# A change to a kernel

A Trainium2 kernel in Tile for eight cores. Each change is traced through the code before it is run; then its result is given, and at the end why.

## The inputs

From the reference program:

~~~python
kernel_name = 'mk_seq_postln_d1_jaxref_r8_02c4b4'
_drawn_inputs = setup_float32
def setup_float32(seed: int=0):
    np.random.seed(seed)
    _w = jnp.asarray
    def _L0_attn_setup():
        import jax, jax.numpy as jnp
        import numpy as np
        DIM = 128
        HEADS = 16
        DIM_HEAD = DIM // HEADS
        LATENT = DIM // 4
        SCALE = DIM_HEAD ** (-0.5)
        key = jax.random.key(0)
        ks = jax.random.split(key, 8)
        B, S = (2, 256)
        init = lambda k, shape, fan_in: jax.random.normal(k, shape, jnp.float32) * fan_in ** (-0.5)
        return {'x': jax.random.normal(ks[0], (B, S, DIM), jnp.float32), 'Wq': init(ks[1], (DIM, DIM), DIM), 'bq': jnp.zeros((DIM,), jnp.float32), 'Wl': init(ks[2], (DIM, LATENT), DIM), 'bl': jnp.zeros((LATENT,), jnp.float32), 'Wk': init(ks[3], (LATENT, DIM), LATENT), 'bk': jnp.zeros((DIM,), jnp.float32), 'Wv': init(ks[4], (LATENT, DIM), LATENT), 'bv': jnp.zeros((DIM,), jnp.float32), 'Wo': init(ks[5], (DIM, DIM), DIM), 'bo': jnp.zeros((DIM,), jnp.float32)}
    _L0_attn_in = _L0_attn_setup()
    def _L0_ffn_setup():
        import jax, jax.numpy as jnp
        import numpy as np
        B, L, H, E, FF, C = (4, 256, 128, 8, 512, 2)
        key = jax.random.key(0)
        ks = jax.random.split(key, 6)
        s = 0.02
        return {'x': jax.random.normal(ks[0], (B, L, H), dtype=jnp.float32), 'Wg': jax.random.normal(ks[1], (H, E), dtype=jnp.float32) * s, 'W1': jax.random.normal(ks[2], (E, H, FF), dtype=jnp.float32) * s, 'b1': jnp.zeros((E, FF), dtype=jnp.float32), 'W2': jax.random.normal(ks[3], (E, FF, H), dtype=jnp.float32) * s, 'b2': jnp.zeros((E, H), dtype=jnp.float32)}
    _L0_ffn_in = _L0_ffn_setup()
    _d = {'L0_attn_x': _L0_attn_in['x'], 'L0_attn_Wq': _L0_attn_in['Wq'], 'L0_attn_bq': _L0_attn_in['bq'], 'L0_attn_Wl': _L0_attn_in['Wl'], 'L0_attn_bl': _L0_attn_in['bl'], 'L0_attn_Wk': _L0_attn_in['Wk'], 'L0_attn_bk': _L0_attn_in['bk'], 'L0_attn_Wv': _L0_attn_in['Wv'], 'L0_attn_bv': _L0_attn_in['bv'], 'L0_attn_Wo': _L0_attn_in['Wo'], 'L0_attn_bo': _L0_attn_in['bo'], 'L0_ffn_Wg': _L0_ffn_in['Wg'], 'L0_ffn_W1': _L0_ffn_in['W1'], 'L0_ffn_b1': _L0_ffn_in['b1'], 'L0_ffn_W2': _L0_ffn_in['W2'], 'L0_ffn_b2': _L0_ffn_in['b2']}
    _x0 = _d['L0_attn_x']
    _d['L0_attn_x'] = jax.random.normal(jax.random.fold_in(jax.random.key(0), 1), (16, 256, 128), dtype=_x0.dtype)
    del _x0
    return _d
def setup_float32(seed=0):
    import zlib
    import numpy as np
    out = dict(_drawn_inputs(seed))
    spreads = {'L0_attn_bq': (0.0, 0.436),
     'L0_attn_bl': (0.0, 0.1),
     'L0_attn_bk': (0.0, 0.8),
     'L0_attn_bv': (0.0, 0.1),
     'L0_attn_bo': (0.0, 0.1),
     'L0_ffn_b1': (0.0, 0.427),
     'L0_ffn_b2': (0.0, 0.1)}
    factors = {}
    for name, (base, spread) in spreads.items():
        noise = np.random.default_rng([zlib.crc32(name.encode()), seed]).standard_normal(out[name].shape)
        drawn = base * np.exp(spread * noise) if base else spread * noise
        out[name] = jnp.asarray(drawn.astype(out[name].dtype))
    for name, factor in factors.items():
        out[name] = (out[name] * factor).astype(out[name].dtype)
    return out
def setup_inputs():
    return {k: jnp.asarray(v).astype(jnp.bfloat16) for k, v in setup_float32(0).items()}
~~~

## The kernel

This version passes the check below. Parts that the changes do not touch are left out, as marked.

~~~python
import numpy as np
import ml_dtypes
import concourse.bass as bass
from concourse import mybir
from concourse.libnrt import CoreAddress, get_dma_mask_from_physical, logical_to_physical_core_id
BF16 = mybir.dt.bfloat16
FP16 = mybir.dt.float16
F32 = mybir.dt.float32
ALU = mybir.AluOpType
ACTF = mybir.ActivationFunctionType
AX = mybir.AxisListType
ET = mybir.EngineType
DIM = 128
NH = 16
DH = 8
LAT = 32
E = 8
FF = 512
K_SEL = 1024
EPS = 1e-5
SCALE = DH ** -0.5
NCAND = 16
SAFE = 72.0
NITER = 6
GROUPS = [list(range(8))]
def input_shard_spec():
    return {"L0_attn_x": (("core_a", "core_b", "hbm"), None, None)}
# ... lines 28 to 44 left out
def kernel(tc, ins, outs):
# ... lines 46 to 52 left out
    NCF = cf_np.shape[1]
    with tc.sbuf_pool(name="w", bufs=1) as wp, tc.sbuf_pool(name="work", bufs=4) as kp, \
            tc.psum_pool(name="small", bufs=1) as smp, tc.manual_schedule(engines={ET.PE, ET.Activation, ET.DVE, ET.Pool, ET.SP}):
        a2a_in = wp.tile([128, 512], F32, name="a2a_in")
        a2a_out = wp.tile([128, 512], F32, name="a2a_out")
        tau_all = wp.tile([128, 8, 1], F32, name="tau_all")
        o_mine = [wp.tile([128, 2, 128], BF16, name=f"o_mine{b}") for b in range(2)]
        o_all = [wp.tile([128, 8, 256], BF16, name=f"o_all{b}") for b in range(2)]
        with tc.collective(replica_groups=GROUPS, shared_outs=[a2a_out[:], tau_all[:], o_all[0][:], o_all[1][:]],
                           sems=4) as cc:
            s_a2a, s_tau, *s_out = cc.sems
            x_sb = wp.tile([128, 4, 128], BF16, name="x_sb")
            identt = wp.tile([128, 128], BF16, name="identt")
            ident = identt[:]
            heads = wp.tile([128, 128], BF16, name="heads")
            hm = wp.tile([128, NH], F32, name="hm")
            vmask = wp.tile([128, 4], F32, name="vmask")
            wl = wp.tile([128, 128], BF16, name="wl")
            wq = wp.tile([128, 128], BF16, name="wq")
            wk = wp.tile([128, 128], BF16, name="wk")
            wv = wp.tile([128, 128], BF16, name="wv")
            bl = wp.tile([128, 1], BF16, name="bl")
            bq = wp.tile([128, 1], BF16, name="bq")
            bo = wp.tile([128, 128], BF16, name="bo")
            wo = wp.tile([128, 128], BF16, name="wo")
            cf = wp.tile([128, NCF], F32, name="cf")
            m16 = wp.tile([128, NCAND], FP16, name="m16")
            wg = wp.tile([128, E], BF16, name="wg")
            wg0 = wp.tile([128, E], BF16, name="wg0")
            w1 = wp.tile([128, E, FF], BF16, name="w1")
            w10 = wp.tile([128, E, FF], BF16, name="w10")
            w2 = wp.tile([128, E, 4, 128], BF16, name="w2")
            b2z = wp.tile([128, 4, 128], BF16, name="b2z")
            dum = wp.tile([1, 8], F32, name="dum")
            onesb = wp.tile([128, 128], BF16, name="onesb")
            km = wp.tile([128, 2, 4, 256], BF16, name="km")
# ... lines 89 to 100 left out
            def xload(eng, b):
                eng.dma_start(out=x_sb[:, 2 * b:2 * b + 2, :], in_=x_d[b].rearrange("(p i) d -> p i d", i=2))
# ... lines 103 to 121 left out
            gbh = wp.tile([128, 128], BF16, name="gbh")
            gb = wp.tile([128, 4, E], F32, name="gb")
            mhalf = wp.tile([128, 4], F32, name="mhalf")
            half = wp.tile([128, 1], F32, name="half")
            latT = wp.tile([128, 512], BF16, name="latT")
            vaug = wp.tile([128, 4, NH, DH + 1], BF16, name="vaug")
            ht = wp.tile([128, 4, 128], BF16, name="ht")
# ... lines 129 to 146 left out
            for g in range(2):
                es = slice(4 * g, 4 * g + 4)
                nc.sync.dma_start(out=w1[1:128, es, :], in_=W1[es, 1:128, :].rearrange("e h f -> h e f"))
                nc.sync.dma_start(out=w10[1:128, es, :],
                                  in_=W1[es, 0:1, :].rearrange("e h f -> h e f").broadcast_to([127, 4, FF]))
            for g in range(2):
                es = slice(4 * g, 4 * g + 4)
# ... lines 154 to 156 left out
            xT = wp.tile([128, 512], BF16, name="xT")
            qT = wp.tile([128, 512], BF16, name="qT")
            qm = wp.tile([128, 2, 4, 256], BF16, name="qm")
            h_sb = wp.tile([128, 4, 128], BF16, name="h_sb")
            hT = wp.tile([128, 4, 128], BF16, name="hT")
            def tok(b):
                return slice(b * 256, (b + 1) * 256)
            def warm(n, tag):
                w_ps = smp.tile([128, 128], F32, name="w_ps", tag=tag)
                for _ in range(n):
                    nc.tensor.matmul(w_ps[:], lhsT=onesb[:], rhs=onesb[:], start=True, stop=True)
            def proj_x(b, tag):
                t_ps = smp.tile([128, 256], BF16, name="t_ps", tag=tag)
                for i in range(2):
                    nc.tensor.transpose(t_ps[:, i * 128:(i + 1) * 128], x_sb[:, 2 * b + i, :], ident)
                nc.vector.tensor_copy(xT[:, tok(b)], t_ps[:])
            def proj_lat(b, tag):
                lat_ps = smp.tile([128, 256], F32, name="lat_ps", tag=tag)
                nc.tensor.matmul(lat_ps[:], lhsT=wl[:], rhs=xT[:, tok(b)], start=True, stop=True)
                nc.vector.tensor_scalar(latT[:, tok(b)], lat_ps[:], bl[:], None, op0=ALU.add)
            def mul_q(b, dst):
                nc.tensor.matmul(dst, lhsT=wq[:], rhs=xT[:, tok(b)], start=True, stop=True)
            def proj_q(b, dst, eng):
                if eng is nc.scalar:
                    nc.scalar.activation(qT[:, tok(b)], dst, ACTF.Identity, bias=bq[:])
                else:
                    nc.vector.tensor_scalar(qT[:, tok(b)], dst, bq[:], None, op0=ALU.add)
            def proj_k(b, dst):
                nc.tensor.matmul(dst, lhsT=wk[:], rhs=latT[:, tok(b)], start=True, stop=True)
            def rows_k(b, src, r, eng):
                rows = slice(32 * r, 32 * r + 32)
                if eng is nc.scalar:
                    nc.scalar.copy(km[rows, b, r, :], src[rows, :])
                else:
                    nc.vector.tensor_copy(km[rows, b, r, :], src[rows, :])
            def mask_q(b, v):
                nc.vector.tensor_scalar(qm[:, b, v, :], qT[:, tok(b)], vmask[:, v:v + 1], None, op0=ALU.mult)
            def proj_v(b, tag):
                v_ps = smp.tile([128, 2, 128], F32, name="v_ps", tag=tag)
                for i in range(2):
                    t = 2 * b + i
                    nc.tensor.matmul(v_ps[:, i, :], lhsT=latT[:, t * 128:(t + 1) * 128], rhs=wv[:],
                                     start=True, stop=True)
                nc.vector.tensor_copy(vaug[:, 2 * b:2 * b + 2, :, 0:DH],
                                      v_ps[:].rearrange("p t (h d) -> p t h d", h=NH))
            UNITS = [(b, jb, rp, vp) for b in range(2) for rp in range(2) for vp in range(2) for jb in range(2)]
            s_tiles, p_tiles, pvs = {}, {}, {}
            def scores(g):
                b, jb, rp, vp = UNITS[g]
                s_ps = bigp.tile([128, 2, 2, 256], F32, name="s_ps", tag="bg")
                s_tiles[g] = s_ps
                for ri in range(2):
                    nc.tensor.matmul(s_ps[:, ri], lhsT=km[:, b, 2 * rp + ri, jb * 128:(jb + 1) * 128],
                                     rhs=qm[:, b, 2 * vp:2 * vp + 2, :], start=True, stop=True)
            def expo(g):
                pt = kp.tile([128, 2, 2, 256], BF16, name="pt")
                p_tiles[g] = pt
                nc.scalar.activation(pt[:], s_tiles.pop(g)[:], ACTF.Exp, scale=SCALE)
            def pvmul(g):
# ... lines 216 to 218 left out
                if first:
                    pvs[b] = smp.tile([128, 2, NH, DH + 1], F32, name="pv", tag="B" if b == 0 else "A")
                pv, pt = pvs[b], p_tiles.pop(g)
                for ri in range(2):
                    for vi in range(2):
                        h = 4 * (2 * rp + ri) + 2 * vp + vi
                        for ib in range(2):
                            nc.tensor.matmul(pv[:, ib, h, :], lhsT=pt[:, ri, vi, ib * 128:(ib + 1) * 128],
                                             rhs=vaug[:, blk, h, :], start=first, stop=(jb == 1),
                                             skip_group_check=True)
                            first = False
            ats, ys, mvs, rss, bnd_ps = {}, {}, {}, {}, {}
            at_all = wp.tile([128, 2, 2, 128], BF16, name="at_all")
            def att_norm(b, rp, n=1):
                pv, H2 = pvs[b], n * NH // 2
                hs = slice(rp * NH // 2, rp * NH // 2 + H2)
                rec = kp.tile([128, 2, H2], F32, name="rec")
                nc.vector.reciprocal(rec[:], pv[:, :, hs, DH])
                nc.vector.tensor_tensor(at_all[:, b].rearrange("p i (h d) -> p i h d", h=NH)[:, :, hs, :],
                                        pv[:, :, hs, 0:DH],
                                        rec[:].unsqueeze(3).broadcast_to([128, 2, H2, DH]), op=ALU.mult)
            def att_res(b, tag):
                yx = smp.tile([128, 260], F32, name="y_ps", tag=tag)
                bnd_ps[b] = yx
                y_ps = yx[:, 0:256].rearrange("p (i d) -> p i d", i=2)
                ys[b] = y_ps
                for i in range(2):
                    nc.tensor.matmul(y_ps[:, i, :], lhsT=ident, rhs=x_sb[:, 2 * b + i, :], start=(i == 0), stop=False,
                                     skip_group_check=True)
                    nc.tensor.matmul(y_ps[:, i, :], lhsT=onesb[:], rhs=bo[:], start=False, stop=False,
                                     skip_group_check=True)
            def att_T(b, tag):
                aT_ps = smp.tile([128, 2, 128], BF16, name="aT_ps", tag=tag)
                for i in range(2):
                    nc.tensor.transpose(aT_ps[:, i, :], at_all[:, b, i, :], ident)
                aT = kp.tile([128, 2, 128], BF16, name="aT")
                nc.vector.tensor_copy(aT[:], aT_ps[:])
                ats[b] = aT
            def att_out(b):
                aT = ats.pop(b)
                for i in range(2):
                    nc.tensor.matmul(ys[b][:, i, :], lhsT=aT[:, i, :], rhs=wo[:], start=False, stop=True,
                                     skip_group_check=True)
            def ln_stats(src, key):
                st = kp.tile([128, 2, 6], F32, name="st")
                mv = kp.tile([128, 2, 2], F32, name="mv")
                for i in range(2):
                    nc.vector.bn_stats(st[:, i, :], src[:, i, :])
                for i in range(2):
                    nc.vector.bn_aggr(mv[:, i, :], st[:, i, :])
                ve = kp.tile([128, 2], F32, name="ve")
                nc.vector.tensor_scalar(ve[:], mv[:, :, 1], EPS, None, op0=ALU.add)
                rs = kp.tile([128, 2], F32, name="rs")
                nc.gpsimd.tensor_tensor(rs[:], ve[:], mhalf[:, 0:2], op=ALU.pow)
                mvs[key], rss[key] = mv, rs
            def att_ht(b):
                for i in range(2):
                    nc.vector.tensor_scalar(ht[:, 2 * b + i, 1:128], ys[b][:, i, 1:128], mvs[b][:, i, 0:1],
                                            rss[b][:, i:i + 1], op0=ALU.subtract, op1=ALU.mult)
            def att_h(b):
                for i in range(2):
                    nc.vector.tensor_scalar(h_sb[:, 2 * b + i, :], ys[b][:, i, :], mvs[b][:, i, 0:1],
                                            rss[b][:, i:i + 1], op0=ALU.subtract, op1=ALU.mult)
            def ht_T(b, tag):
                hT_ps = smp.tile([128, 2, 128], BF16, name="hT_ps", tag=tag)
                for i in range(2):
                    nc.tensor.transpose(hT_ps[:, i, :], ht[:, 2 * b + i, :], ident)
                nc.vector.tensor_copy(hT[:, 2 * b:2 * b + 2, :], hT_ps[:])
            hTf = hT[:].rearrange("p t k -> p (t k)")
            def logits(b, tag):
                l_ps = smp.tile([128, 256], F32, name="l_ps", tag=tag)
                nc.tensor.matmul(l_ps[:], lhsT=wgr[:].rearrange("p e c -> p (e c)"), rhs=hTf[:, tok(b)],
                                 start=True, stop=True)
                nc.vector.tensor_copy(a2a_in[:, tok(b)], l_ps[:])
            lt = wp.tile([128, 4, E], F32, name="lt")
            lts = {}
            def logits_T(t):
                if t == 0:
                    lts[0] = smp.tile([128, 4, E], F32, name="lt_ps", tag="A")
                nc.tensor.matmul(lts[0][:, t, :], lhsT=a2a_in[:, t * 128:(t + 1) * 128],
                                 rhs=identf.rearrange("p (e c) -> p e c", c=NCAND)[:, :, 0],
                                 start=True, stop=True)
                if t == 3:
                    nc.vector.tensor_copy(lt[:], lts[0][:])
            wgp = wp.tile([128, E], BF16, name="wgp")
            wgr = wp.tile([128, E, NCAND], BF16, name="wgr")
            w1p = wp.tile([128, E, FF], BF16, name="w1p")
            sq = wp.tile([128, E], BF16, name="sq")
            bnd2 = wp.tile([128, 1], F32, name="bnd2")
            bnd = wp.tile([128, 1], F32, name="bnd")
            off = wp.tile([128, 1 + NITER], F32, name="off")
            stp = wp.tile([128, NITER, NCAND + 1], F32, name="stp")
            def prep_gate():
                nc.vector.tensor_sub(wgp[:], wg[:], wg0[:])
                nc.vector.tensor_copy(wgr[:], wgp[:].unsqueeze(2).broadcast_to([128, E, NCAND]))
                nc.vector.tensor_mul(sq[:], wg[:], wg[:])
            def prep_norm(tag):
                nrm_ps = smp.tile([128, E], F32, name="nrm_ps", tag=tag)
                nc.tensor.matmul(nrm_ps[:], lhsT=onesb[:], rhs=sq[:], start=True, stop=True)
                nc.vector.tensor_reduce(bnd2[:], nrm_ps[:], axis=AX.X, op=ALU.max)
                nc.vector.tensor_scalar(bnd2[:], bnd2[:], 128.0 * 1.05, 1e-12, op0=ALU.mult, op1=ALU.add)
                nc.gpsimd.tensor_tensor(bnd[:], bnd2[:], half[:], op=ALU.pow)
            def prep_steps():
                nc.vector.tensor_scalar(off[:], cf[:, C0:C1], bnd[:], None, op0=ALU.mult)
                nc.vector.tensor_scalar(stp[:, :, 0:NCAND], cf[:, C1:C2].rearrange("p (i c) -> p i c", c=NCAND),
                                        bnd[:], None, op0=ALU.mult)
            def prep_w1(e):
                nc.gpsimd.tensor_sub(w1p[:, e, :], w1[:, e, :], w10[:, e, :])
            FU = [(b, e) for b in range(2) for e in range(E)]
            u_tiles, h_tiles, y2s = {}, {}, {}
            ysb = wp.tile([128, E, 4, 128], BF16, name="ysb")
            def ffn1(f, half_):
                b, e = FU[f]
                if half_ == 0:
                    u_tiles[f] = fp.tile([128, 4, 256], F32, name="u_ps", tag="u")
                for c in (2 * half_, 2 * half_ + 1):
                    nc.tensor.matmul(u_tiles[f][:, c, :], lhsT=w1p[:, e, c * 128:(c + 1) * 128], rhs=hTf[:, tok(b)],
                                     start=True, stop=True)
            def gelu(f):
                hid = kp.tile([128, 4, 256], BF16, name="hid")
                h_tiles[f] = hid
                nc.scalar.activation(hid[:], u_tiles.pop(f)[:], ACTF.Gelu)
            def ffn2(f, i):
                b, e = FU[f]
                if i == 0:
                    y2s[f] = fp.tile([128, 2, 128], F32, name="y2", tag="y2")
                hid = h_tiles[f]
                for c in range(4):
                    nc.tensor.matmul(y2s[f][:, i, :], lhsT=hid[:, c, i * 128:(i + 1) * 128], rhs=w2[:, e, c, :],
                                     start=(c == 0), stop=(c == 3))
            def ffn_ev(f):
                b, e = FU[f]
                y2 = y2s.pop(f)
                if f in GATED:
                    for i in range(2):
                        nc.scalar.activation(ysb[:, e, 2 * b + i, :], y2[:, i, :], ACTF.Copy,
                                             scale=gb[:, 2 * b + i, e:e + 1])
                elif f % 4 == 3:
                    nc.scalar.copy(ysb[:, e, 2 * b:2 * b + 2, :], y2[:])
                else:
                    nc.vector.tensor_copy(ysb[:, e, 2 * b:2 * b + 2, :], y2[:])
            cmp = wp.tile([128, 512], FP16, name="cmp")
            srch = {}
            def search_init():
                n_ps = smp.tile([128, NCAND + 1], F32, name="n_ps", tag="B")
                nc.vector.memset(n_ps[:, NCAND:NCAND + 1], 1e9)
                srch["n"] = n_ps
                srch["cand"] = off[:, 0:1]
            def search_count(it):
                cnt = kp.tile([128, 1], FP16, name="cnt")
                with nc.allow_low_precision(reason="counts up to 512 are exact in fp16"):
                    nc.vector.tensor_scalar(cmp[:], a2a_out[:], srch["cand"], 0.0, op0=ALU.is_ge, op1=ALU.add,
                                            accum_out=cnt[:])
                srch["cnt"] = cnt
                nc.vector.tensor_add(stp[:, it, NCAND:NCAND + 1], srch["cand"], off[:, it + 1:it + 2])
            def search_sum(it):
                nc.tensor.matmul(srch["n"][:, 0:NCAND], lhsT=srch["cnt"][:].broadcast_to([128, 128]), rhs=m16[:],
                                 start=True, stop=True)
            def search_update(it):
                ge = kp.tile([128, NCAND + 1], F32, name="ge")
                cand = kp.tile([128, 1], F32, name="cand")
                nc.vector.scalar_tensor_tensor(ge[:], srch["n"][:], float(K_SEL) - 0.5, stp[:, it, :],
                                               op0=ALU.is_ge, op1=ALU.mult, accum_out=cand[:])
                srch["cand"] = cand[:]
            def search_send():
                inc = cc.remote_dma_broadcast_einops(tau_all[:], srch["cand"], remote_sem=s_tau,
                                                     repeat="R p f -> S p R f")
                cc.wait_inc(s_tau, inc, acquire=[tau_all[:]])
            sg = wp.tile([128, 4, E], F32, name="sg")
            gT = wp.tile([128, 128], BF16, name="gT")
            zs = {}
            def gate_sig():
                nc.scalar.activation(sg[:], lt[:], ACTF.Tanh, scale=0.5)
                nc.vector.tensor_scalar(sg[:], sg[:], 0.5, 0.5, op0=ALU.mult, op1=ALU.add)
            def gates():
                gm = wp.tile([128, 4, E], F32, name="gm")
                nc.vector.tensor_tensor(gm[:], lt[:], tau_all[:].rearrange("p r f -> p (r f)").unsqueeze(1).broadcast_to([128, 4, E]), op=ALU.is_ge)
                nc.vector.tensor_tensor(gb[:], gm[:], sg[:], op=ALU.mult)
                nc.gpsimd.tensor_copy(gbh[:, 0:32].rearrange("p (t e) -> p t e", e=E), gb[:])
            def gates_T():
                gT_ps = smp.tile([128, 128], BF16, name="gT_ps", tag="A")
                nc.tensor.transpose(gT_ps[:], gbh[:], ident)
                nc.vector.tensor_copy(gT[:], gT_ps[:])
            dgs = {}
            def diag(t, e, eng):
                dg = dgp.tile([128, 128], BF16, name="dg", tag=f"dg{t}_{e}")
                dgs[t, e] = dg
                if eng == "v":
                    nc.vector.tensor_scalar(dg[:], ident, gb[:, t, e:e + 1], None, op0=ALU.mult)
                elif eng == "p":
                    nc.gpsimd.tensor_scalar(dg[:], ident, gb[:, t, e:e + 1], 1.0, op0=ALU.mult, op1=ALU.mult)
                else:
                    nc.scalar.activation(dg[:], ident, ACTF.Copy, scale=gb[:, t, e:e + 1])
            def comb_start(b, tag):
                z_ps = smp.tile([128, 2, 128], F32, name="z_ps", tag=tag)
                zs[b] = z_ps
                for i in range(2):
                    t = 2 * b + i
                    nc.tensor.matmul(z_ps[:, i, :], lhsT=ident, rhs=h_sb[:, t, :], start=(i == 0), stop=False,
                                     skip_group_check=True)
                    nc.tensor.matmul(z_ps[:, i, :], lhsT=gT[:], rhs=b2z[:, t, :], start=False, stop=False,
                                     skip_group_check=True)
            def comb(b, i, e, last):
                t = 2 * b + i
                lhsT = ident if 8 * b + e in GATED else dgs[t, e][:]
                nc.tensor.matmul(zs[b][:, i, :], lhsT=lhsT, rhs=ysb[:, e, t, :], start=False, stop=last,
                                 skip_group_check=True)
            nbs = {}
            def final_bias(b):
                nm = kp.tile([128, 2], F32, name="nm")
                nc.vector.tensor_scalar(nm[:], mvs[2 + b][:, :, 0], -1.0, None, op0=ALU.mult)
                nb = kp.tile([128, 2], F32, name="nb")
                nc.gpsimd.tensor_tensor(nb[:], nm[:], rss[2 + b][:], op=ALU.mult)
                nbs[b] = nb
            def final(b, i, on_act):
                z, mv, rs = zs[b], mvs[2 + b], rss[2 + b]
                if on_act:
                    nc.scalar.activation(o_mine[b][:, i, :], z[:, i, :], ACTF.Identity, scale=rs[:, i:i + 1],
                                         bias=nbs[b][:, i:i + 1])
                else:
                    nc.vector.tensor_scalar(o_mine[b][:, i, :], z[:, i, :], mv[:, i, 0:1], rs[:, i:i + 1],
                                            op0=ALU.subtract, op1=ALU.mult)
            def phys(arm, r):
                return logical_to_physical_core_id(arm.logical - arm.logical % 8 + r, arm.node_id_4)
            def deliver():
                ov = out[:, :, :].rearrange("(r b) (p i) d -> b p r (i d)", r=8, b=2, i=2)
                for arm in tc.SwitchCoreId([ET.Pool, ET.SP, ET.Activation], n=512):
                    me = arm.logical % 8
                    if me == 0:
                        for b in range(2):
                            nc.scalar.dma_start(out=ov[b][:, 0], in_=o_mine[b][:].rearrange("p t h -> p (t h)"))
                        for b in range(2):
                            inc = sum(get_dma_mask_from_physical(phys(arm, r), phys(arm, 0)).bit_count()
                                      for r in range(1, 8))
                            cc.wait_inc(s_out[b], inc, acquire=[o_all[b][:]])
                            nc.sync.dma_start(out=ov[b][:, 1:5], in_=o_all[b][:, 1:5])
                            nc.scalar.dma_start(out=ov[b][:, 5:8], in_=o_all[b][:, 5:8])
# ... lines 456 to 461 left out
            mk = wp.tile([128, 2], F32, name="mk")
            flag = wp.tile([1, 1], mybir.dt.int32, name="flag")
            def k_max(b, src):
                nc.vector.tensor_reduce(mk[:, b:b + 1], src, axis=AX.X, op=ALU.max, apply_absolute_value=True)
            prod = wp.tile([128, 1], BF16, name="prod")
            overs = wp.tile([128, 1], BF16, name="overs")
            def bound_prod():
                mq = wp.tile([128, 1], F32, name="mq")
                nc.vector.tensor_reduce(mq[:], qT[:], axis=AX.X, op=ALU.max, apply_absolute_value=True)
                nc.vector.scalar_tensor_tensor(prod[:], mk[:, 0:1], mk[:, 1:2], mq[:], op0=ALU.max, op1=ALU.mult)
            def bound_heads():
                hs = bnd_ps[0][:, 256:257]
                nc.tensor.matmul(hs, lhsT=heads[:], rhs=prod[:], start=False, stop=True, skip_group_check=True)
                nc.vector.tensor_scalar(overs[:], hs, SAFE / SCALE, None, op0=ALU.is_gt)
            def bound_flag():
                n_over = bnd_ps[0][0:1, 258:259]
                nc.tensor.matmul(n_over, lhsT=overs[:], rhs=onesb[:, 0:1], start=False, stop=True,
                                 skip_group_check=True)
                nc.vector.tensor_copy(flag[:], n_over)
            def attention_max():
                with tc.For_i(0, 2, 1) as b, tc.For_i(0, 2, 1) as i, tc.For_i(0, 4, 1) as r:
                    s_ps = bigp.tile([128, 4, 256], F32, name="sx_ps", tag="bg")
                    for v in range(4):
                        nc.tensor.matmul(s_ps[:, v, :],
                                         lhsT=qm[:].rearrange("p b v t -> p (b v t)")[
                                             :, bass.ds(b * 1024 + i * 128 + v * 256, 128)],
                                         rhs=km[:].rearrange("p b r t -> p (b r t)")[
                                             :, bass.ds(b * 1024 + r * 256, 256)], start=True, stop=True)
                    nm = xp.tile([128, 4], F32, name="nm")
                    nc.vector.tensor_reduce(nm[:], s_ps[:], axis=AX.X, op=ALU.max)
                    nc.vector.tensor_scalar(nm[:], nm[:], -SCALE, None, op0=ALU.mult)
                    px = xp.tile([128, 4, 256], BF16, name="px")
                    for v in range(4):
                        nc.scalar.activation(px[:, v, :], s_ps[:, v, :], ACTF.Exp, scale=SCALE, bias=nm[:, v:v + 1])
                    t_ps = bigp.tile([128, 8, 128], BF16, name="tx_ps", tag="bg")
                    for k in range(8):
                        nc.tensor.transpose(t_ps[:, k, :], px[:, k // 2, (k % 2) * 128:(k % 2 + 1) * 128], ident)
                    pT = xp.tile([128, 8, 128], BF16, name="pT")
                    nc.vector.tensor_copy(pT[:], t_ps[:])
                    o_ps = bigp.tile([128, 4, DH + 1], F32, name="ox_ps", tag="bg")
                    D1 = DH + 1
                    for k in range(8):
                        nc.tensor.matmul(o_ps[:, k // 2, :], lhsT=pT[:, k, :],
                                         rhs=vaug[:].rearrange("p t h d -> p (t h d)")[
                                             :, bass.ds(b * (2 * NH * D1) + r * (4 * D1)
                                                        + ((k % 2) * NH + k // 2) * D1, D1)],
                                         start=(k % 2 == 0), stop=(k % 2 == 1))
                    nc.vector.tensor_copy(
                        pvs[1][:].rearrange("p i h d -> p (i h d)")[
                            :, bass.ds(i * (NH * D1) + r * (4 * D1), 4 * D1)].rearrange("p (h d) -> p h d", d=D1),
                        o_ps[:])
                    rx = xp.tile([128, 4], F32, name="rx")
                    nc.vector.reciprocal(rx[:], o_ps[:, :, DH])
                    nc.vector.tensor_tensor(
                        at_all[:].rearrange("p b i f -> p (b i f)")[
                            :, bass.ds(b * 256 + i * 128 + r * 32, 32)].rearrange("p (h d) -> p h d", d=DH),
                        o_ps[:, :, 0:DH], rx[:].unsqueeze(2).broadcast_to([128, 4, DH]), op=ALU.mult)
            with tc.psum_pool(name="big", bufs=3) as bigp:
                warm(16, "B")
                proj_x(0, "A")
                q0 = bigp.tile([128, 256], F32, name="q0", tag="bg")
                k0 = bigp.tile([128, 256], F32, name="k0", tag="bg")
                warm(4, "B")
                proj_lat(0, "A")
                nc.vector.tensor_reduce(vmask[:], hm[:].rearrange("p (r v) -> p v r", v=4), axis=AX.X, op=ALU.add)
                mul_q(0, q0[:])
                proj_q(0, q0[:], nc.scalar)
                warm(4, "B")
                proj_k(0, k0[:])
                rows_k(0, k0, 0, nc.scalar)
                rows_k(0, k0, 1, nc.scalar)
                mask_q(0, 0)
                mask_q(0, 1)
                warm(7, "B")
                scores(0)
                scores(1)
# ... lines 538 to 545 left out
                def side(g):
                    if g == 0:
                        proj_lat(1, "A")
                    elif g == 1:
                        t = smp.tile([128, 2, 256], F32, name="qk1", tag="A")
# ... lines 551 to 556 left out
                        for r in range(2):
                            rows_k(1, t[:, 1, :], r, nc.vector)
                    elif g == 2:
                        for r in range(2, 4):
                            rows_k(1, qk1["k"], r, nc.vector)
# ... lines 562 to 564 left out
                    elif g == 5:
                        proj_v(1, "A")
                        bound_prod()
                        prep_gate()
                    elif g == 6:
                        prep_norm("A")
                        prep_w1(0)
                        prep_w1(1)
                    elif g == 7:
                        att_norm(0, 0, 2)
                    elif g == 8:
                        prep_steps()
                    elif g == 9:
                        att_T(0, "B")
                    elif g == 10:
                        att_res(0, "B")
                        att_out(0)
                        bound_heads()
                        ln_stats(ys[0], 0)
                        prep_w1(2)
                        prep_w1(3)
                        prep_w1(4)
                    elif g == 11:
                        bound_flag()
                        att_norm(1, 0)
                    elif g == 12:
                        att_ht(0)
                        att_h(0)
                    elif g == 14:
                        ht_T(0, "B")
                for g in range(16):
                    expo(g)
                    if g + 2 < 16:
# ... lines 598 to 602 left out
                with tc.sbuf_pool(name="xp", bufs=2) as xp:
                    with tc.If(over != 0, preferred_fallthrough_block=False):
                        attention_max()
                        att_T(0, "B")
                        att_res(0, "B")
                        att_out(0)
                        ln_stats(ys[0], 0)
                        att_ht(0)
                        att_h(0)
                        ht_T(0, "B")
            with tc.psum_pool(name="ffn", bufs=2, reuse_waits="tile") as fp, tc.sbuf_pool(name="dgp", bufs=1) as dgp:
                nc.scalar.activation(dum[:], dum[:], ACTF.Gelu)
                GATED = {14, 15}
                ev = []
                def at(t, fn, *a):
                    ev.append((t, len(ev), fn, a))
                T0, TF = 2.3, 1.06
                at(-1, att_norm, 1, 1)
                at(-1, att_res, 1, "B")
                at(1.9, logits, 0, "A")
                at(0.3, ffn1, 0, 0)
                at(0.45, ffn1, 0, 1)
                at(0.2, att_T, 1, "A")
                at(1.3, ffn1, 1, 0)
                at(1.65, att_out, 1)
                at(1.85, ffn1, 1, 1)
                at(2.0, ln_stats, ys, 1)
                at(3.5, att_ht, 1)
                at(4.25, ht_T, 1, "A")
                at(6.0, att_h, 1)
                at(4.7, logits, 1, "A")
                def send_logits():
                    inc = cc.remote_dma_broadcast_einops(a2a_out[:], a2a_in[:], remote_sem=s_a2a,
                                                         rearrange="R (S c) f -> S (R c) f")
                    cc.wait_inc(s_a2a, inc, acquire=[a2a_out[:]])
                at(5.9, send_logits)
                at(2.1, prep_w1, 5)
                at(2.2, prep_w1, 6)
                at(2.3, prep_w1, 7)
                for t in range(4):
                    at(9.0 + 1.6 * t, logits_T, t)
                at(6.1, search_init)
                at(14.2, gate_sig)
                TS, TI = 7.4, 1.47
                for it in range(NITER):
                    at(TS + TI * it, search_count, it)
                    at(TS + TI * it + .74, search_sum, it)
                    at(TS + TI * it + 1.15, search_update, it)
                TE = TS + TI * NITER
                at(TE, search_send)
                TG = TE + 1.9
                at(TG, gates)
                for f in range(16):
                    base = T0 + TF * f
                    at(base - 1.0, gelu, f)
                    if f + 2 < 16:
                        at(base, ffn1, f + 2, 0)
                        at(base + .26, ffn1, f + 2, 1)
                    at(base + .53, ffn2, f, 0)
                    at(base + .79, ffn2, f, 1)
                    at(base + 1.25, ffn_ev, f)
                def diags(b, e0, e1, engs):
                    k = 0
                    for e in range(e0, e1):
                        if 8 * b + e in GATED:
                            continue
                        for i in range(2):
                            diag(2 * b + i, e, engs[k % len(engs)])
                            k += 1
                def combine(b, e0, e1):
                    for e in range(e0, e1):
                        for i in range(2):
                            comb(b, i, e, e == E - 1)
                at(TG + .5, diags, 0, 0, 2, "vpvv")
                at(TG + 1.2, gates_T)
                at(TG + 1.21, diags, 0, 2, 8, "pvpvvpvvpvpv")
                at(TG + 1.4, comb_start, 0, "A")
                at(TG + 1.5, combine, 0, 0, 8)
                at(TG + 1.6, diags, 1, 0, 6, "avvpvvavvpva")
                at(TG + 2.0, ln_stats, zs, 0)
                at(TG + 2.05, final_bias, 0)
                at(TG + 2.1, comb_start, 1, "B")
                at(TG + 2.5, combine, 1, 0, 6)
                at(TG + 2.6, combine, 1, 6, 8)
                at(TG + 2.7, ln_stats, zs, 1)
                at(TG + 2.75, final_bias, 1)
                at(TG + 2.8, final, 0, 0, True)
                at(TG + 2.8, final, 0, 1, True)
                at(TG + 3, final, 1, 0, False)
                at(TG + 3, final, 1, 1, True)
                ev.sort(key=lambda q: (q[0], q[1]))
                for _, _, fn, a in ev:
                    if fn is ln_stats:
                        a = (a[0][a[1]], a[1] + (2 if a[0] is zs else 0))
                    fn(*a)
                deliver()
~~~

## The check

Each version is built for the chip and then run in the instruction-level simulator with its race detector on. The run must end, and the outputs must be finite and agree with the reference within bounds. A version can fail by a data race, a semaphore race, a deadlock, NaN or inf, wrong values, a read of memory that it has not written, or a refusal by the build. The simulator fills memory that was never written with NaN and refuses most reads of bytes that still belong to an earlier tile. Tile gives a tile its slot at its first write; tiles of one tag take their slots in the order in which the code first writes them, while other ready work may be reordered; a deadlock over slots is found when the kernel is built.

## Change 1, to the kernel above

~~~diff
--- before.py
+++ after.py
@@ -59,8 +59,8 @@
         o_mine = [wp.tile([128, 2, 128], BF16, name=f"o_mine{b}") for b in range(2)]
         o_all = [wp.tile([128, 8, 256], BF16, name=f"o_all{b}") for b in range(2)]
         with tc.collective(replica_groups=GROUPS, shared_outs=[a2a_out[:], tau_all[:], o_all[0][:], o_all[1][:]],
-                           sems=4) as cc:
-            s_a2a, s_tau, *s_out = cc.sems
+                           sems=5) as cc:
+            s_tau, s_a2a, s_out = cc.sems[0], cc.sems[1:3], cc.sems[3:5]
             x_sb = wp.tile([128, 4, 128], BF16, name="x_sb")
             identt = wp.tile([128, 128], BF16, name="identt")
             ident = identt[:]
@@ -161,8 +161,11 @@
             hT = wp.tile([128, 4, 128], BF16, name="hT")
             def tok(b):
                 return slice(b * 256, (b + 1) * 256)
+            pools = {}
+            def ps_pool(tag):
+                return pools.get(tag, smp)
             def warm(n, tag):
-                w_ps = smp.tile([128, 128], F32, name="w_ps", tag=tag)
+                w_ps = ps_pool(tag).tile([128, 128], F32, name="w_ps", tag=tag)
                 for _ in range(n):
                     nc.tensor.matmul(w_ps[:], lhsT=onesb[:], rhs=onesb[:], start=True, stop=True)
             def proj_x(b, tag):
@@ -238,7 +241,7 @@
                                         pv[:, :, hs, 0:DH],
                                         rec[:].unsqueeze(3).broadcast_to([128, 2, H2, DH]), op=ALU.mult)
             def att_res(b, tag):
-                yx = smp.tile([128, 260], F32, name="y_ps", tag=tag)
+                yx = ps_pool(tag).tile([128, 272], F32, name="y_ps", tag=tag)
                 bnd_ps[b] = yx
                 y_ps = yx[:, 0:256].rearrange("p (i d) -> p i d", i=2)
                 ys[b] = y_ps
@@ -248,7 +251,7 @@
                     nc.tensor.matmul(y_ps[:, i, :], lhsT=onesb[:], rhs=bo[:], start=False, stop=False,
                                      skip_group_check=True)
             def att_T(b, tag):
-                aT_ps = smp.tile([128, 2, 128], BF16, name="aT_ps", tag=tag)
+                aT_ps = ps_pool(tag).tile([128, 2, 128], BF16, name="aT_ps", tag=tag)
                 for i in range(2):
                     nc.tensor.transpose(aT_ps[:, i, :], at_all[:, b, i, :], ident)
                 aT = kp.tile([128, 2, 128], BF16, name="aT")
@@ -280,13 +283,13 @@
                     nc.vector.tensor_scalar(h_sb[:, 2 * b + i, :], ys[b][:, i, :], mvs[b][:, i, 0:1],
                                             rss[b][:, i:i + 1], op0=ALU.subtract, op1=ALU.mult)
             def ht_T(b, tag):
-                hT_ps = smp.tile([128, 2, 128], BF16, name="hT_ps", tag=tag)
+                hT_ps = ps_pool(tag).tile([128, 2, 128], BF16, name="hT_ps", tag=tag)
                 for i in range(2):
                     nc.tensor.transpose(hT_ps[:, i, :], ht[:, 2 * b + i, :], ident)
                 nc.vector.tensor_copy(hT[:, 2 * b:2 * b + 2, :], hT_ps[:])
             hTf = hT[:].rearrange("p t k -> p (t k)")
             def logits(b, tag):
-                l_ps = smp.tile([128, 256], F32, name="l_ps", tag=tag)
+                l_ps = ps_pool(tag).tile([128, 256], F32, name="l_ps", tag=tag)
                 nc.tensor.matmul(l_ps[:], lhsT=wgr[:].rearrange("p e c -> p (e c)"), rhs=hTf[:, tok(b)],
                                  start=True, stop=True)
                 nc.vector.tensor_copy(a2a_in[:, tok(b)], l_ps[:])
@@ -312,10 +315,10 @@
                 nc.vector.tensor_sub(wgp[:], wg[:], wg0[:])
                 nc.vector.tensor_copy(wgr[:], wgp[:].unsqueeze(2).broadcast_to([128, E, NCAND]))
                 nc.vector.tensor_mul(sq[:], wg[:], wg[:])
-            def prep_norm(tag):
-                nrm_ps = smp.tile([128, E], F32, name="nrm_ps", tag=tag)
-                nc.tensor.matmul(nrm_ps[:], lhsT=onesb[:], rhs=sq[:], start=True, stop=True)
-                nc.vector.tensor_reduce(bnd2[:], nrm_ps[:], axis=AX.X, op=ALU.max)
+            def prep_norm():
+                nrm = bnd_ps[0][:, 264:264 + E]
+                nc.tensor.matmul(nrm, lhsT=onesb[:], rhs=sq[:], start=False, stop=True, skip_group_check=True)
+                nc.vector.tensor_reduce(bnd2[:], nrm, axis=AX.X, op=ALU.max)
                 nc.vector.tensor_scalar(bnd2[:], bnd2[:], 128.0 * 1.05, 1e-12, op0=ALU.mult, op1=ALU.add)
                 nc.gpsimd.tensor_tensor(bnd[:], bnd2[:], half[:], op=ALU.pow)
             def prep_steps():
@@ -358,12 +361,23 @@
                 else:
                     nc.vector.tensor_copy(ysb[:, e, 2 * b:2 * b + 2, :], y2[:])
             cmp = wp.tile([128, 512], FP16, name="cmp")
-            srch = {}
+            srch = {"cand": off[:, 0:1]}
+            def send_logits(b):
+                inc = cc.remote_dma_broadcast_einops(a2a_out[:, tok(b)], a2a_in[:, tok(b)], remote_sem=s_a2a[b],
+                                                     rearrange="R (S c) f -> S (R c) f")
+                cc.wait_inc(s_a2a[b], inc, acquire=[a2a_out[:, tok(b)]])
             def search_init():
                 n_ps = smp.tile([128, NCAND + 1], F32, name="n_ps", tag="B")
                 nc.vector.memset(n_ps[:, NCAND:NCAND + 1], 1e9)
                 srch["n"] = n_ps
-                srch["cand"] = off[:, 0:1]
+            def search_first(b):
+                if b == 0:
+                    srch["cnt2"] = kp.tile([128, 2], FP16, name="cnt2")
+                with nc.allow_low_precision(reason="counts up to 512 are exact in fp16"):
+                    nc.vector.tensor_scalar(cmp[:, tok(b)], a2a_out[:, tok(b)], srch["cand"], 0.0, op0=ALU.is_ge,
+                                            op1=ALU.add, accum_out=srch["cnt2"][:, b:b + 1])
+                if b == 0:
+                    nc.vector.tensor_add(stp[:, 0, NCAND:NCAND + 1], srch["cand"], off[:, 1:2])
             def search_count(it):
                 cnt = kp.tile([128, 1], FP16, name="cnt")
                 with nc.allow_low_precision(reason="counts up to 512 are exact in fp16"):
@@ -372,8 +386,10 @@
                 srch["cnt"] = cnt
                 nc.vector.tensor_add(stp[:, it, NCAND:NCAND + 1], srch["cand"], off[:, it + 1:it + 2])
             def search_sum(it):
-                nc.tensor.matmul(srch["n"][:, 0:NCAND], lhsT=srch["cnt"][:].broadcast_to([128, 128]), rhs=m16[:],
-                                 start=True, stop=True)
+                parts = [srch["cnt2"][:, 0:1], srch["cnt2"][:, 1:2]] if it == 0 else [srch["cnt"][:]]
+                for k, c in enumerate(parts):
+                    nc.tensor.matmul(srch["n"][:, 0:NCAND], lhsT=c.broadcast_to([128, 128]), rhs=m16[:],
+                                     start=(k == 0), stop=(k == len(parts) - 1))
             def search_update(it):
                 ge = kp.tile([128, NCAND + 1], F32, name="ge")
                 cand = kp.tile([128, 1], F32, name="cand")
@@ -517,6 +533,7 @@
                             :, bass.ds(b * 256 + i * 128 + r * 32, 32)].rearrange("p (h d) -> p h d", d=DH),
                         o_ps[:, :, 0:DH], rx[:].unsqueeze(2).broadcast_to([128, 4, DH]), op=ALU.mult)
             with tc.psum_pool(name="big", bufs=3) as bigp:
+                pools["bg"] = bigp
                 warm(16, "B")
                 proj_x(0, "A")
                 q0 = bigp.tile([128, 256], F32, name="q0", tag="bg")
@@ -565,33 +582,38 @@
                     elif g == 5:
                         proj_v(1, "A")
                         bound_prod()
-                        prep_gate()
-                    elif g == 6:
-                        prep_norm("A")
                         prep_w1(0)
                         prep_w1(1)
+                        prep_w1(2)
+                    elif g == 6:
+                        prep_gate()
                     elif g == 7:
                         att_norm(0, 0, 2)
                     elif g == 8:
-                        prep_steps()
+                        att_T(0, "B")
                     elif g == 9:
-                        att_T(0, "B")
-                    elif g == 10:
                         att_res(0, "B")
                         att_out(0)
                         bound_heads()
                         ln_stats(ys[0], 0)
-                        prep_w1(2)
+                    elif g == 10:
+                        prep_norm()
+                        bound_flag()
                         prep_w1(3)
-                        prep_w1(4)
                     elif g == 11:
-                        bound_flag()
                         att_norm(1, 0)
-                    elif g == 12:
                         att_ht(0)
                         att_h(0)
+                        prep_steps()
+                        prep_w1(4)
+                    elif g == 13:
+                        ht_T(0, "B")
+                        warm(14, "bg")
                     elif g == 14:
-                        ht_T(0, "B")
+                        logits(0, "bg")
+                    elif g == 15:
+                        att_res(1, "B")
+                        warm(10, "bg")
                 for g in range(16):
                     expo(g)
                     if g + 2 < 16:
@@ -603,49 +625,48 @@
                 with tc.sbuf_pool(name="xp", bufs=2) as xp:
                     with tc.If(over != 0, preferred_fallthrough_block=False):
                         attention_max()
-                        att_T(0, "B")
-                        att_res(0, "B")
+                        att_T(0, "bg")
+                        att_res(0, "bg")
                         att_out(0)
                         ln_stats(ys[0], 0)
                         att_ht(0)
                         att_h(0)
-                        ht_T(0, "B")
+                        ht_T(0, "bg")
+                        logits(0, "bg")
             with tc.psum_pool(name="ffn", bufs=2, reuse_waits="tile") as fp, tc.sbuf_pool(name="dgp", bufs=1) as dgp:
                 nc.scalar.activation(dum[:], dum[:], ACTF.Gelu)
                 GATED = {14, 15}
                 ev = []
                 def at(t, fn, *a):
                     ev.append((t, len(ev), fn, a))
-                T0, TF = 2.3, 1.06
+                T0, TF = 2.65, 1.05
                 at(-1, att_norm, 1, 1)
-                at(-1, att_res, 1, "B")
-                at(1.9, logits, 0, "A")
-                at(0.3, ffn1, 0, 0)
-                at(0.45, ffn1, 0, 1)
-                at(0.2, att_T, 1, "A")
-                at(1.3, ffn1, 1, 0)
-                at(1.65, att_out, 1)
-                at(1.85, ffn1, 1, 1)
+                at(-1, send_logits, 0)
+                at(0.9, ffn1, 0, 0)
+                at(1.1, ffn1, 0, 1)
+                at(1.3, att_T, 1, "A")
+                at(1.45, ffn1, 1, 0)
+                at(1.65, ffn1, 1, 1)
+                at(1.9, att_out, 1)
                 at(2.0, ln_stats, ys, 1)
-                at(3.5, att_ht, 1)
-                at(4.25, ht_T, 1, "A")
-                at(6.0, att_h, 1)
-                at(4.7, logits, 1, "A")
-                def send_logits():
-                    inc = cc.remote_dma_broadcast_einops(a2a_out[:], a2a_in[:], remote_sem=s_a2a,
-                                                         rearrange="R (S c) f -> S (R c) f")
-                    cc.wait_inc(s_a2a, inc, acquire=[a2a_out[:]])
-                at(5.9, send_logits)
+                at(6.2, search_init)
+                at(2.15, search_first, 0)
+                at(3.8, att_ht, 1)
+                at(4.6, ht_T, 1, "A")
+                at(5.2, logits, 1, "A")
+                at(5.8, att_h, 1)
+                at(5.9, send_logits, 1)
                 at(2.1, prep_w1, 5)
                 at(2.2, prep_w1, 6)
                 at(2.3, prep_w1, 7)
                 for t in range(4):
-                    at(9.0 + 1.6 * t, logits_T, t)
-                at(6.1, search_init)
+                    at(7.6 + 1.5 * t, logits_T, t)
                 at(14.2, gate_sig)
-                TS, TI = 7.4, 1.47
+                TS, TI = 7.0, 1.45
+                at(TS, search_first, 1)
                 for it in range(NITER):
-                    at(TS + TI * it, search_count, it)
+                    if it:
+                        at(TS + TI * it, search_count, it)
                     at(TS + TI * it + .74, search_sum, it)
                     at(TS + TI * it + 1.15, search_update, it)
                 TE = TS + TI * NITER
@@ -660,7 +681,7 @@
                         at(base + .26, ffn1, f + 2, 1)
                     at(base + .53, ffn2, f, 0)
                     at(base + .79, ffn2, f, 1)
-                    at(base + 1.25, ffn_ev, f)
+                    at(base + 1.1, ffn_ev, f)
                 def diags(b, e0, e1, engs):
                     k = 0
                     for e in range(e0, e1):
@@ -673,23 +694,26 @@
                     for e in range(e0, e1):
                         for i in range(2):
                             comb(b, i, e, e == E - 1)
-                at(TG + .5, diags, 0, 0, 2, "vpvv")
-                at(TG + 1.2, gates_T)
-                at(TG + 1.21, diags, 0, 2, 8, "pvpvvpvvpvpv")
-                at(TG + 1.4, comb_start, 0, "A")
-                at(TG + 1.5, combine, 0, 0, 8)
-                at(TG + 1.6, diags, 1, 0, 6, "avvpvvavvpva")
-                at(TG + 2.0, ln_stats, zs, 0)
-                at(TG + 2.05, final_bias, 0)
-                at(TG + 2.1, comb_start, 1, "B")
-                at(TG + 2.5, combine, 1, 0, 6)
-                at(TG + 2.6, combine, 1, 6, 8)
-                at(TG + 2.7, ln_stats, zs, 1)
-                at(TG + 2.75, final_bias, 1)
-                at(TG + 2.8, final, 0, 0, True)
-                at(TG + 2.8, final, 0, 1, True)
-                at(TG + 3, final, 1, 0, False)
-                at(TG + 3, final, 1, 1, True)
+                TY = T0 + TF * 16
+                at(TG + .4, gates_T)
+                at(TG + .3, diags, 0, 0, 1, "v")
+                at(TG + .41, diags, 0, 1, 8, "vpv")
+                at(TG + .5, comb_start, 0, "A")
+                for e in range(8):
+                    at(TG + .9 + .3 * e, combine, 0, e, e + 1)
+                TC = TG + 3.1
+                at(TG + 2.4, diags, 1, 0, 6, "vpvavavpva")
+                at(TC, ln_stats, zs, 0)
+                at(TC, final_bias, 0)
+                at(TC, comb_start, 1, "B")
+                for e in range(8):
+                    at(TC + .05 + .05 * e, combine, 1, e, e + 1)
+                at(TC + 1.5, final, 0, 0, True)
+                at(TC + 1.5, final, 0, 1, True)
+                at(TC + 1.2, ln_stats, zs, 1)
+                at(TC + 1.3, final_bias, 1)
+                at(TC + 2.3, final, 1, 0, False)
+                at(TC + 2.3, final, 1, 1, True)
                 ev.sort(key=lambda q: (q[0], q[1]))
                 for _, _, fn, a in ev:
                     if fn is ln_stats:
~~~

### Trace

1. Hunks, in order.
 - Semaphores: `sems=5`; index 0 is `s_tau`, 1 and 2 are `s_a2a`, 3 and 4 are `s_out`.
 - `ps_pool(tag)`: `smp` unless the tag is "bg", then `bigp`. Used by `warm`, `att_res`, `att_T`, `ht_T`, `logits`.
 - `y_ps` grows from 260 to 272 columns; `prep_norm` uses columns 264:272 with `start=False`.
 - `send_logits(b)` and `search_first(b)` work per 256-column half; `cnt2` is [128, 2] FP16; `search_sum(0)` becomes two matmuls.
 - `side`: gate, norm and attention steps move; `logits(0, "bg")`, `att_res(1, "B")` and two `warm(…, "bg")` enter the attention loop.
 - The `If` body moves to tag "bg" and repeats `logits`.
 - FFN schedule: new times, combine split per expert.

2. Semaphores. `cc.sems[1:3]` holds two and `cc.sems[3:5]` holds two, so `s_out[b]` in `deliver` is still indexed 0 and 1. Could one half's arrivals satisfy the other half's wait? Each half increments its own `s_a2a[b]`, so different increments never meet one wait.

3. PSUM space. `smp` holds tags A and B, one bank each. `bigp` holds three slots of [128, 2, 2, 256] F32 = 4096 B = 2 banks, 6 in all; the total is 8. `y_ps` is 272 × 4 = 1088 B, below 2048. New "bg" tiles are smaller than 4096 B. The FFN pool is 2 × 2 for `u` plus 2 × 1 for `y2` = 6, plus 2 = 8.

4. "bg" rotation. Is there a slot cycle at the end of the loop? At g=13 the loop issues `expo(13)` first; the place of `scores(15)` relative to `side(13)` is in left-out lines, so both orders are tried. With `scores(15)` first it takes the slot of score tile 12, and `warm(14)` takes 13's slot. With `side` first these swap. `logits(0)` at g=14 can take the slot freed by `expo(14)`, and `warm(10)` at g=15 that of `expo(15)`. Each freeing exponential is issued earlier in program order, so no cycle forms either way. Inside the `If`, `aT_ps`, `y_ps`, `hT_ps`, `l_ps` use three slots; `l_ps` reuses the first, whose copy to `aT` comes before it.

5. Tag B. The writes run: `pv` of b=0 (last read by `att_norm(0, 0, 2)` at g=7), `aT_ps` g=8, `y_ps` g=9, `hT_ps` g=13, `y_ps` of b=1 at g=15, `n_ps` at 6.2, `z_ps` at TC. Does anything claim B while `ys[1]` is open? The `If` body formerly used "B" and now uses "bg". `ys[1]` is last read by `att_h(1)` at 5.8, before `search_init` at 6.2. `att_h(0)` at g=11 is the last read of `ys[0]` before g=13.
 Tag A: `pv` of b=1 until `att_norm(1, 1)` at -1, `aT_ps` 1.3, `hT_ps` 4.6, `l_ps` 5.2, `lt_ps` 7.6 to 12.1, `gT_ps`, `z_ps`. Each reader precedes the next writer.

6. `prep_norm` in the shared bank. Would `start=False` add onto stale data? `att_res(0)` at g=9 opens the bank with `start=(i == 0)`. The Trainium skill's PSUM page says that flag clears the bits of the whole 2 KiB bank over the written quadrants, all four here, and that a matmul without it overwrites where the bit is clear. Columns 264:272 are written by nobody else (0:256, 256 and 258 are the others), so the norm is overwritten cleanly at g=10. `sq` is written by `prep_gate` at g=6, `bnd` by the Pool power at g=10, and `prep_steps` reads it at g=11. PE writes against VectorE reads of `ln_stats` in this bank are same-tile, same-bank pairs, which Tile orders.

7. `ys[1]` left open across the `If`. Its partial sum (x plus `bo`) is written at g=15 and completed by `att_out(1)` at 1.9. Do the intervening `start=True` matmuls clear its bits? `warm(10, "bg")`, the branch and `ffn1` write `bigp` or `fp` banks; the `smp` allocations in between use A. B's bits survive. The branch replaces `ys[0]`, `mvs[0]` and `rss[0]`, none of which is read after it.

8. First half of the logits. `logits(0)` at g=14 needs `wgr` (g=6) and `hT` of b=0 (g=13). If the branch runs, `ht_T(0, "bg")` and `logits(0, "bg")` rewrite `a2a_in[:, 0:256]` before `send_logits(0)` at -1. `logits(1)` writes columns 256:512 at 5.2 while the first send may still read 0:256: disjoint bytes. The second send follows at 5.9. On the receiver, `search_first(0)` reads 0:256 after the acquire of that slice; the other half lands in 256:512. `search_count(1)` reads all after both acquires.

9. Cross-core waiting. Does the early wait block a peer? Each core sends half 0 before waiting for half 0, and nothing before that send waits on another core's data. `prep_w1(5..7)` and the power of `ln_stats(1)` may queue behind the wait, yet no peer's half 0 needs them. Half 1 likewise.

10. Search. `srch["cand"]` starts as `off[:, 0:1]`, written by `prep_steps` at g=11, and changes only in `search_update(0)` at 7.0 + 1.15 = 8.15, after both `search_first` calls (2.15 and 7.0). `cnt2` columns 0 and 1 are both written before `search_sum(0)` at 7.74. There k=0 has `start=True` and k=1 accumulates, so `n` is the sum of the halves; each is at most 256, exact in FP16. Column 1 of `cnt2` sits at 2 bytes, element-aligned. Column 16 of `n_ps` is memset at 6.2 and data are not cleared by the flag. `stp[:, 0, 16]` is set once by `search_first(0)`; the loop's `if it:` skips only iteration 0's count. Iterations 1 to 5 are as before.

11. FFN times. f=0: `ffn1` 0.9 and 1.1, gelu 1.65, `ffn2` 3.18 and 3.44, evacuation 3.75. `ffn1(8)` at 2.65 + 6 × 1.05 = 8.95 follows `ht_T(1)` at 4.6. `ffn1(5)` at 5.8 follows `prep_w1(5)` at 2.1. f=14 evacuates at 18.45, after gates at TG = 7.0 + 8.7 + 1.9 = 17.6. `y2` of f reuses f-2's slot, evacuated 1.53 earlier in time.

12. Combine. Diagonals for b=0 are issued at 17.9 and 18.01, combine from 18.5 to 20.6, `ln_stats` at TC = 20.7. f=15 evacuates at 19.5, before `combine(1, …)` from 20.75 to 21.1; diagonals for b=1 come at 20.0. `ln_stats(zs, 1)` is at 21.9, its bias at 22.0, `final` at 22.2 and 23.0. Expert 7 still carries `stop`. `TY` is unused.

13. Forecast. No fault stands on the printed lines. The riskiest new access is the half-width exchange into `a2a_out[:, tok(b)]`, closed by the separate `s_a2a[b]` and `acquire=[a2a_out[:, tok(b)]]`; whether the collective accepts a slice of a shared output the Trainium skill does not say. The second risk, the norm in `y_ps`, is closed by `start=(i == 0)`. The version is expected to pass.

Verdict before the run: it passes the check (chance of passing: 79 in 100).

### Result

The version passed the check.

## Why change 1 passed

A near version deadlocked:

~~~text
concourse.bass_interp.DeadlockException: Deadlock detected!
Tile n_ps_771 (needed by I-772, InstMemset from kernel.py::371) is waiting for a slot of tag 'B' of pool 'small' (bufs=1); all of that tag's slots are held by y_ps_602.
If the tiles on a line above must be live at the same time, raise bufs= for their tag or give some of them another tag.
Core 0, ins I-775, InstTensorScalarPtr from kernel.py::378 deadlocked waiting for instruction I-772, InstMemset from kernel.py::371 to start in instruction I-775
Core 0, ins I-776, InstTensorTensor from kernel.py::381 deadlocked waiting for instruction I-775, InstTensorScalarPtr from kernel.py::378 to start in instruction I-776
[cut]
~~~

From that version to this one:

~~~diff
--- before.py
+++ after.py
@@ -362,5 +362,5 @@
                     nc.vector.tensor_copy(ysb[:, e, 2 * b:2 * b + 2, :], y2[:])
             cmp = wp.tile([128, 512], FP16, name="cmp")
-            srch = {}
+            srch = {"cand": off[:, 0:1]}
             def send_logits(b):
                 inc = cc.remote_dma_broadcast_einops(a2a_out[:, tok(b)], a2a_in[:, tok(b)], remote_sem=s_a2a[b],
@@ -371,5 +371,4 @@
                 nc.vector.memset(n_ps[:, NCAND:NCAND + 1], 1e9)
                 srch["n"] = n_ps
-                srch["cand"] = off[:, 0:1]
             def search_first(b):
                 if b == 0:
@@ -651,5 +650,5 @@
                 at(1.9, att_out, 1)
                 at(2.0, ln_stats, ys, 1)
-                at(2.1, search_init)
+                at(6.2, search_init)
                 at(2.15, search_first, 0)
                 at(3.8, att_ht, 1)
~~~

The place most easily broken is the one-slot tag "B". The change moves `att_res(1, "B")` to g=15, so `y_ps` of b=1 holds that slot across the branch. Its last readers are VectorE instructions: the `bn_stats` of `ln_stats` at 2.0, `att_ht(1)` at 3.8 and `att_h(1)` at 5.8. The next claimant of "B" is `n_ps`, whose first write is the VectorE `memset` in `search_init`. `at(6.2, search_init)` places that write after `att_h(1)`, so the slot is free when VectorE reaches it.

The near version had `at(2.1, search_init)`. Its message says that `n_ps_771`, needed by the memset I-772, waits for tag 'B' (bufs=1), held by `y_ps_602`. I-775 and I-776, `search_first`'s `tensor_scalar` and `tensor_add`, wait behind it. VectorE follows the written order, and `att_ht(1)` at 3.8 and `att_h(1)` at 5.8, which must run before the slot is free, are written after 2.1 on that engine, whose order `tc.manual_schedule` fixes, so they stand in the same blocked queue; the cut message does not name them. The rule comes from the code and the message: a tile takes its slot at its first write, and one in-order engine cannot wait for a release that its own later instructions give.

Moving the call past `search_first(0)` at 2.15 would leave `srch["cand"]` unset there; `srch = {"cand": off[:, 0:1]}` supplies it.

On a chip. No chip run of this version is shown, and a pass in the simulator leaves that open.

The trace in hindsight. The forecast was right. Step 5 decided it, with 5.8 before 6.2 on tag B; step 10 covers the early `cand`.

Step 9 is false in "may queue behind the wait": `cc.wait_inc` executes nothing by default and holds no engine; later accesses to the acquired slice wait, here `search_first(0)` on VectorE. Its "Half 1 likewise" is also wrong: VectorE's copy in `logits(1)`, at 5.2, stands behind `search_first(0)`, which waits for the peers' half 0. No cycle follows, since no half 0 send waits on a peer's data.

Step 10 is false in "changes only in `search_update(0)`": all six updates set `srch["cand"]`, the first at 8.15.

Step 4 rested on left-out lines. The pass settles, for the checker, step 13's doubt about slices of a shared output.

To carry over. When a tile of a one-buffer PSUM tag is made to live longer, or the next tile of that tag is written earlier, check that the next tile of that tag has its first write, on an in-order engine, after that engine's last read of the old tile. If the call that moves also set a name, check who now sets it before its first use.
